# A change to a kernel

A Trainium2 kernel in raw Bass. Each change is traced through the code before it is run; then its result is given, and at the end why.

## The inputs

The reference program's inputs, by name, type and shape:

~~~text
x: float32 [10000, 128]
adj: float32 [10000, 10000]
L0_gnn_item_feat: float32 [10000, 128]
L0_gnn_W_item: float32 [128, 128]
L0_gnn_b_item: float32 [128]
L0_gnn_W_user: float32 [128, 128]
L0_gnn_b_user: float32 [128]
L1_gnn_W: float32 [128, 128]
L1_gnn_a: float32 [256, 1]
~~~

## The kernel

This version passes the check below. Parts that the changes do not touch are left out, as marked.

~~~python
from contextlib import ExitStack
import concourse.bass as bass
from concourse import mybir
ALU = mybir.AluOpType
ACT = mybir.ActivationFunctionType
F32 = mybir.dt.float32
U8 = mybir.dt.uint8
U32 = mybir.dt.uint32
AX_X = mybir.AxisListType.X
P = 128
D = 128
Q = 32
A = P // Q
IB = 512
TPB = IB // P
SB = 2 * IB
SPC = 8
LN_EPS = 1e-5
SLOPE = 0.2
F_CAP = 75.0
LEAST = 1e-37
LOWEST = -3.0e38
def resnorm_two_graph_layers(nc, x, adj, item, w_item, b_item, w_user, b_user, w_att, a_att, out):
    N = x.shape[0]
    NB = N // IB
    TAIL = N - NB * IB
    TG = -(-TAIL // Q)
    TW = TG * Q
    STEPS = -(-N // P)
    WIN = STEPS * Q
    BASE = [0, WIN, 2 * WIN, N - WIN]
    DUP = 3 * WIN - BASE[3]
    NC = -(-STEPS // SPC)
    LS = STEPS - (NC - 1) * SPC
    NP = NB * IB + IB
    HC = NC // 2
    RAW = 5
    HG = IB // Q // 2
    PW = 2 * SPC * Q
    UPB = NC
    HALVES = 2 * NC
    NK = (NB + 1) // 2
    KW = IB + TAIL
    TZ = D + 2
    OD = D + 1
    SG = 4
    SGROUPS = -(-STEPS // SG)
    S1 = 64
    ITEM_GROUPS = [(0,)] + [(c, c + 1) for c in range(1, NC - 1, 2)] + [(NC - 1,)]
    WB = IB // 4
    assert NC % 2 == 0 and NB % 2 == 1 and UPB % RAW == 0 and 0 < DUP < P and TG > HG and NK == NC
    assert TAIL == 2 * P + 16 and S1 % SG == 0 and BASE[3] + S1 * Q <= NB * IB
    def steps_of(c):
        return SPC if c < NC - 1 else LS
    with ExitStack() as ctx:
        def sb(name, shape, dt=F32):
            return ctx.enter_context(nc.sbuf_tensor(name, shape, dt))
        def sem(name):
            return ctx.enter_context(nc.semaphore(name))
        mask_dram = nc.dram_tensor("mask_scratch", [NB + 1, P, NC * WB], U32, kind="Internal").ap()
        x1_dram = nc.dram_tensor("x1_scratch", [NP, D], F32, kind="Internal").ap()
        t_dram = nc.dram_tensor("t_scratch", [1, NP], F32, kind="Internal").ap()
        s_dram = nc.dram_tensor("s_scratch", [1, NP], F32, kind="Internal").ap()
# ... lines 64 to 67 left out
        sums, quot, relu_p, exp_n, x1_in = (area_h[:, 2 * uw + i * SB:2 * uw + (i + 1) * SB] for i in range(5))
# ... lines 69 to 93 left out
        ident = z_right[:, 0:P]
        ones = sb("ones", [P, P])
        drop_last = sb("drop_last", [P, P])
        w_in = sb("w_in", [P, 3, D])
# ... lines 98 to 102 left out
        b_user_col = sb("b_user_col", [P, 1])
        eps_col = sb("eps_col", [P, 1])
        x1_acc = sb("x1_acc", [P, IB])
        x_mean = sb("x_mean", [P, P])
        wh_mean = sb("wh_mean", [P, D])
        ts_col = sb("ts_col", [P, 2, TPB])
        ts_row = sb("ts_row", [2 * TPB, P])
        t_max = sb("t_max", [P, NB + 2])
# ... lines 111 to 115 left out
        a_col = sb("a_col", [P, STEPS])
        ab_col = sb("ab_col", [P, STEPS])
        c_col = sb("c_col", [P, STEPS])
        den = sb("den", [P, 4, 2 * TPB])
        stats = sb("stats", [P, 2 * TPB, 6])
        mv = sb("mv", [P, 2 * TPB, 2])
        std_o = sb("std_o", [P, 2 * TPB])
        rstd_o = sb("rstd_o", [P, 2 * TPB])
        mean_r = sb("mean_r", [P, 2 * TPB])
        banks = [ctx.enter_context(nc.psum_tensor(f"bank{i}", [P, IB], F32)) for i in range(8)]
# ... lines 126 to 130 left out
        acc2 = (banks[0:2], banks[2:4])
        ps_out = banks[4:7]
        ps_top = banks[7]
        ps_last = banks[4:8]
# ... lines 135 to 185 left out
        ab_made = sem("ab_made")
# ... lines 187 to 189 left out
        s_capped = sem("s_capped")
        f_ready = sem("f_ready")
        x1_sum_product = sem("x1_sum_product")
        x1_mean_made = sem("x1_mean_made")
        wh_mean_product = sem("wh_mean_product")
        wh_mean_ready = sem("wh_mean_ready")
        mask_loaded = [sem("mask_loaded0"), sem("mask_loaded1")]
        mask_unpacked = sem("mask_unpacked")
        weights_made = sem("weights_made")
        step_contracted = sem("step_contracted")
        sums_sb = sem("sums_sb")
        out_product = sem("out_product")
        den_sb = sem("den_sb")
        den_steps = sem("den_steps")
        quotients = sem("quotients")
        exp_done = sem("exp_done")
        elu_done = sem("elu_done")
        x1_loaded = sem("x1_loaded")
# ... lines 208 to 212 left out
        rows_ready = sem("rows_ready")
        rows_stored = sem("rows_stored")
        pair_product = sem("pair_product")
        pair_den = sem("pair_den")
        pair_quotient = sem("pair_quotient")
        pair_exp = sem("pair_exp")
        pair_elu = sem("pair_elu")
        pair_residual = sem("pair_residual")
# ... lines 221 to 224 left out
        def blocks(eng, body):
            body(0, 0, IB, True)
            body(1, 1, IB, False)
            body(2, 0, IB, False)
            with eng.Fori(3, NB - 1, 2) as k:
                body(k, 1, IB, False)
                body(k + 1, 0, IB, False)
            body(NB, 1, TW, False)
        def super_blocks(eng, body):
            body(0, 0, SB, True)
            body(1, 1, SB, False)
            with eng.Fori(1, NK // 2 - 1) as half:
                body(2 * half, 0, SB, False)
                body(2 * half + 1, 1, SB, False)
            body(NK - 2, 0, SB, False)
            body(NK - 1, 1, KW, False)
        def is_first(k):
            return isinstance(k, int) and k == 0
        def tiles_of(width):
            return [(t, min(P, width - t * P)) for t in range(-(-width // P))]
        def last_pairs():
            tiles = tiles_of(KW)
            return [(g, tiles[2 * g:2 * g + 2]) for g in range(-(-len(tiles) // 2))]
# ... lines 248 to 312 left out
            def block_loads(k, par, width, first):
                for u in range(UPB):
                    if first and u < RAW:
                        continue
                    if u == 0:
                        load_x(k, width)
                    load_adjacency(sp, k, u, width, (0, 1))
            blocks(sp, block_loads)
            def load_mask(k, par):
                for half in range(2):
                    src = mask_dram[bass.ds(2 * k + half, 1), :, :].rearrange("o p (c w) -> (o p) c w", w=WB)
                    sp.dma_start(packed_in[:, par, :, half * WB:(half + 1) * WB], src).then_inc(mask_loaded[par], 16)
            def load_x1(k):
                if not is_first(k):
                    sp.wait_ge(residual2_added, k)
                sp.dma_start(x1_in.rearrange("p (t d) -> p t d", d=D),
                             x1_dram[bass.ds(k * SB, SB), :].rearrange("(t p) d -> p t d", p=P)).then_inc(x1_loaded, 16)
            def load_t(part):
                lo, hi = (0, S1) if part == 0 else (S1, STEPS)
                for a in range(A):
                    src = t_dram[:, BASE[a] + lo * Q:BASE[a] + hi * Q].rearrange("o (s j) -> (o s) j", j=Q)
                    if part == 0:
                        src = src.rearrange("(b s) j -> s b j", s=Q)
                        dst = t_blocks[a * Q:(a + 1) * Q, 0:S1].rearrange("p (b j) -> p b j", j=Q)
                    else:
                        dst = t_blocks[a * Q:a * Q + hi - lo, S1:S1 + Q]
                    sp.dma_start(dst, src).then_inc(t_loaded[part], 16)
            def load_right(part):
                lo, hi = ((0, S1 // 2), (S1 // 2, S1), (S1, STEPS))[part]
                for a in range(A):
                    rows = x1_dram[BASE[a] + lo * Q:BASE[a] + hi * Q, :]
                    sp.dma_start(awh[a * Q:(a + 1) * Q, lo:hi, :], rows.rearrange("(s j) d -> j s d", j=Q)).then_inc(awh_loaded[part], 16)
# ... lines 345 to 370 left out
            def layer2(k, par, width, first):
                if not (isinstance(k, int) and k >= NK - 1):
                    if not (isinstance(k, int) and k >= NK - 2):
                        sp.wait_ge(mask_unpacked, (k + 1) * NC)
                        load_mask(k + 2, par)
                    load_x1(k + 1)
# ... lines 377 to 413 left out
        def _(pe):
            def item_transposes(c):
                for group, chunks in enumerate(ITEM_GROUPS):
                    if c == chunks[0]:
                        pe.wait_ge(item_loaded[group], 16 * A)
                if c >= 2:
                    pe.wait_ge(item_turned_sb, c - 1)
                order = ident.rearrange("p (a g j) -> p g a j", a=A, j=Q // SPC) if steps_of(c) == SPC else ident
                for s in range(steps_of(c)):
                    to = item_banks[c % 2][s // 4][:, (s % 4) * P:(s % 4 + 1) * P]
                    mm = nc.tensor.transpose(to, h[:, c * SPC + s, :], order)
                mm.then_inc(item_turned, 1)
            def h_products(c):
                n = steps_of(c)
                pe.wait_ge(item_turned_sb, c + 1)
                if c >= 2:
                    pe.wait_ge(h_ready, c - 1)
                for s in range(n):
                    mm = nc.tensor.matmul(h_banks[c % 2][s // 4][:, (s % 4) * D:(s % 4 + 1) * D],
                                          item_t[:, c % 2, s * P:(s + 1) * P], w_t[:, 0, :], start=True, stop=True)
                mm.then_inc(h_product, 1)
# ... lines 435 to 457 left out
            def z_rows(k, width):
                pe.wait_ge(residual_added, k + 1)
                if is_first(k):
                    pe.wait_ge(z_right_made, 1)
                else:
                    pe.wait_ge(x1_rows_ready, k)
                for t, m in tiles_of(width):
                    mm = nc.tensor.matmul(ps_z[t // 2][0:m, (t % 2) * TZ:(t % 2 + 1) * TZ], yz[:, t * P:t * P + m], z_right[:, :],
                                          start=True, stop=True)
                mm.then_inc(z_rows_ready, 1)
            def scores_back(k):
                pe.wait_ge(scores_made, k + 1)
                if not is_first(k):
                    pe.wait_ge(scores_sb, k)
                nc.tensor.transpose(ps_tst[0:2 * TPB, 0:P], ts_col[:, :, :].rearrange("p o t -> p (o t)"), ident).then_inc(scores_turned, 1)
            def contract(k, par, width, first):
                live = width if width == IB else TAIL
                for c in range(NC):
# ... lines 476 to 485 left out
                    for s in range(steps_of(c)):
                        mm = nc.tensor.matmul(acc1[par][:, 0:live], h[:, c * SPC + s, :],
                                              adj_t[:, c % 2, s * width:s * width + live],
                                              start=(c == 0 and s == 0), stop=(c == NC - 1 and s == LS - 1))
                    mm.then_inc(chunk_contracted, 1)
                    if first:
                        weight_products(c)
# ... lines 493 to 500 left out
            pe.wait_ge(top_partial, 1)
            nc.tensor.transpose(ps_top[0:1, 0:P], t_part[:, :], ident).then_inc(top_turned, 1)
            pe.wait_ge(top_found, 1)
            nc.tensor.matmul(ps_top[:, P:P + 1], ones[0:1, :], t_top[0:1, 0:1], start=True, stop=True).then_inc(top_broadcast, 1)
            scores_back(NB)
            def out_products(k, width):
                pe.wait_ge(sums_sb, 2 * (k + 1))
                if not is_first(k):
                    pe.wait_ge(quotients, k)
                for t, m in tiles_of(width):
                    mm = nc.tensor.matmul(ps_out[t // 3][0:m, (t % 3) * OD:(t % 3 + 1) * OD], sums[:, t * P:t * P + m], w_fin[:, :],
                                          start=True, stop=True)
                mm.then_inc(out_product, 1)
            def layer2(k, par, width, first):
                if not (isinstance(k, int) and k < 2):
                    pe.wait_ge(sums_sb, 2 * (k - 1))
                for b in range(STEPS):
                    if first and b % SG == 0:
# ... lines 519 to 526 left out
                    if first and b == 40:
                        pe.wait_ge(x1_summed, NB + 1)
                        for t in range(TPB):
                            mm = nc.tensor.matmul(ps_top[:, 0:P], x1_acc[:, t * P:(t + 1) * P], ones[:, :],
                                                  start=t == 0, stop=t == TPB - 1)
                        mm.then_inc(x1_sum_product, 1)
                    if first and b == 48:
                        pe.wait_ge(x1_mean_made, 1)
                        nc.tensor.matmul(ps_top[:, 2 * P:2 * P + D], x_mean[:, :], w_in[:, 2, :], start=True, stop=True).then_inc(wh_mean_product, 1)
            super_blocks(pe, layer2)
            pe.wait_ge(quotients, NK - 1)
            for g, tiles in last_pairs():
                pe.wait_ge(sums_sb, 2 * NK - 1 if g < 2 else 2 * NK)
                for t, m in tiles:
                    mm = nc.tensor.matmul(ps_last[g][0:m, (t % 2) * OD:(t % 2 + 1) * OD], sums[:, t * P:t * P + m], w_fin[:, :],
                                          start=True, stop=True)
                mm.then_inc(pair_product, 1)
        @block.vector
        def _(dve):
            dve.wait_ge(w_item_turned, 1)
            nc.vector.tensor_copy(w_t[:, 0, :], banks[0][:, 0:D]).then_inc(w_item_turned_sb, 1)
            def half_transposed(k, c, half, width):
                u = 2 * (c // 2) + half
                steps = steps_of(c)
                groups = HG if half == 0 or width == IB else TG - HG
                if c % 2 == 0:
                    dve.wait_ge(adj_loaded[u % RAW], (k * (UPB // RAW) + u // RAW + 1) * (16 * A))
                if half == 0 and not (is_first(k) and c < 2):
                    dve.wait_ge(chunk_contracted, k * NC + c - 1)
                    dve.wait_ge(mask_made, k * NC + c - 1)
                dst = adj_t[:, c % 2, 0:steps * width].rearrange("p (s g i) -> p s g i", s=steps, i=Q)[:, :, half * HG:half * HG + groups, :]
                src = raw[:, u % RAW, 0:groups, (c % 2) * SPC * Q:((c % 2) * SPC + steps) * Q].rearrange("p g (s i) -> p s g i", i=Q)
                nc.vector.transpose(dst, src).then_inc(half_turned, 1)
            def residual(k, width):
                dve.wait_ge(relu_done, k + 1)
                nc.vector.tensor_tensor(yz[:, 0:width], yz[:, 0:width], x_t[:, 0:width], ALU.add).then_inc(residual_added, 1)
            def x_transposed(k, width):
                dve.wait_ge(x_loaded, (4 if width == IB else 8) * 16 + 64 * k)
                if not is_first(k):
                    dve.wait_ge(residual_added, k)
                nc.vector.transpose(x_t[:, 0:width], x_in[:, 0:width]).then_inc(x_turned, 1)
            def z_of(t):
                return ps_z[t // 2], (t % 2) * TZ
            def row_stats1(k, width):
                dve.wait_ge(z_rows_ready, k + 1)
                tiles = tiles_of(width)
                for t, m in tiles:
                    bank, at = z_of(t)
                    last = nc.vector.bn_stats(stats[0:m, t, :], bank[0:m, at:at + D])
                last.then_inc(norm1_stats, 1)
                dve.wait_ge(norm1_stats, k + 1)
                nc.vector.nop(nofuse=True)
                for t, m in tiles:
                    last = nc.vector.bn_aggr(mv[0:m, t, :], stats[0:m, t, :])
                last.then_inc(norm1_moments, 1)
# ... lines 582 to 600 left out
            def normed(k, width):
                if not is_first(k):
                    dve.wait_ge(x1_stored_dram, 16 * k)
                    dve.wait_ge(x1_summed, k)
                for t, m in tiles_of(width):
                    bank, at = z_of(t)
                    last = nc.vector.tensor_scalar(x1_rows[0:m, t, :], bank[0:m, at:at + D], mv[0:m, t, 0:1],
                                                   rstd_o[0:m, t:t + 1], ALU.subtract, ALU.mult)
                last.then_inc(x1_rows_ready, 1)
            def summed(k, width):
                dve.wait_ge(x1_rows_ready, k + 1)
                if width == IB:
                    nc.vector.tensor_tensor(x1_acc[:, :], x1_acc[:, :], x1_rows.rearrange("p t d -> p (t d)"), ALU.add).then_inc(x1_summed, 1)
                else:
                    dve.wait_ge(x1_summed, k)
                    nc.vector.tensor_tensor(x1_acc[:, 0:2 * D], x1_acc[:, 0:2 * D], x1_rows[:, 0:2, :].rearrange("p t d -> p (t d)"), ALU.add)
                    live = TAIL - 2 * P
                    nc.vector.tensor_tensor(x1_acc[0:live, 2 * D:3 * D], x1_acc[0:live, 2 * D:3 * D], x1_rows[0:live, 2, :], ALU.add).then_inc(x1_summed, 1)
            packs = packing[:, :].rearrange("p (s w) -> p s w", w=WB)
            def pack1(k, c, width):
                dve.wait_ge(mask_made, k * NC + c + 1)
                w = width // 4
                m = mask_out[:, c % 2, 0:SPC * width].bitcast(U32).rearrange("p (s w) -> p s w", s=SPC)
                nc.vector.scalar_tensor_tensor(out=packs[:, 0:4, 0:w], in0=m[:, 0:4, :], scalar=4, in1=m[:, 4:8, :],
                                               op0=ALU.logical_shift_left, op1=ALU.bitwise_or).then_inc(packed_to_4, 1)
            def pack2(k, c, width):
                dve.wait_ge(packed_to_4, k * NC + c + 1)
                w = width // 4
                nc.vector.scalar_tensor_tensor(out=packs[:, 4:6, 0:w], in0=packs[:, 0:2, 0:w], scalar=2, in1=packs[:, 2:4, 0:w],
                                               op0=ALU.logical_shift_left, op1=ALU.bitwise_or).then_inc(packed_to_2, 1)
            def pack3(k, c, width):
                dve.wait_ge(packed_to_2, k * NC + c + 1)
                if c % HC == 0 and not is_first(k):
                    dve.wait_ge(masks_stored[c // HC], 16 * k)
                w = width // 4
                at = (c % HC) * WB
                nc.vector.scalar_tensor_tensor(out=packed[:, c // HC, at:at + w], in0=packs[:, 4, 0:w], scalar=1,
                                               in1=packs[:, 5, 0:w], op0=ALU.logical_shift_left, op1=ALU.bitwise_or).then_inc(packed_to_1, 1)
# ... lines 639 to 709 left out
            def capped(k):
                dve.wait_ge(s_loaded[0 if is_first(k) else 1], 16)
                mine = f_row[:, 0:SB] if is_first(k) else f_row[:, bass.ds(k * SB, SB)]
                nc.vector.tensor_scalar(mine, mine, shift[:, 2:3], None, ALU.min).then_inc(s_capped, 1)
            def ab_columns(part):
                lo, hi = (0, S1) if part == 0 else (S1, STEPS)
                dve.wait_ge(columns_made, part + 1)
                nc.vector.tensor_tensor(ab_col[:, lo:hi], a_col[:, lo:hi], bit_inv[:, lo:hi], ALU.mult).then_inc(ab_made, 1)
            dve.wait_ge(shifts_made, 1)
            capped(0)
# ... lines 720 to 723 left out
            summed(NB, TAIL)
            def unpack(k, par, width, c):
                w = width // 4
                n = steps_of(c)
                if c == 0:
                    dve.wait_ge(mask_loaded[par], (k + 1) * 16 if par == 1 else (k + 2) * 16)
                if is_first(k) and c == 0:
                    dve.wait_ge(chunk_contracted, NC * (NB + 1))
                if not (is_first(k) and c < 2):
                    dve.wait_ge(weights_made, k * STEPS + ((c - 1) * SPC if c > 0 else -LS))
                nc.vector.tensor_tensor(unpacked[:, c % 2, 0:n, 0:w], packed_in[:, par, c, None, 0:w].to_broadcast([P, n, w]),
                                        bit_of[:, 0:n, None].to_broadcast([P, n, w]), ALU.bitwise_and).then_inc(mask_unpacked, 1)
            def quotient(k, width):
                nt = len(tiles_of(width))
                dve.wait_ge(den_sb, k + 1)
                nc.vector.tensor_scalar(den[:, 1, 0:nt], den[:, 0, 0:nt], 0.0, None, ALU.is_equal)
                nc.vector.tensor_scalar(den[:, 2, 0:nt], den[:, 0, 0:nt], LEAST, None, ALU.max).then_inc(den_steps, 1)
                dve.wait_ge(den_steps, 3 * k + 1)
                nc.vector.tensor_tensor(den[:, 2, 0:nt], den[:, 1, 0:nt], den[:, 2, 0:nt], ALU.max).then_inc(den_steps, 1)
                dve.wait_ge(den_steps, 3 * k + 2)
                nc.vector.reciprocal(den[:, 3, 0:nt], den[:, 2, 0:nt]).then_inc(den_steps, 1)
                if is_first(k):
                    dve.wait_ge(wh_mean_ready, 1)
                else:
                    dve.wait_ge(rows_ready, k)
                for t, m in tiles_of(width):
                    at = (t % 3) * OD
                    last = nc.vector.scalar_tensor_tensor(out=quot[0:m, t * D:(t + 1) * D], in0=wh_mean[0:m, :], scalar=den[0:m, 1, t:t + 1],
                                                          in1=ps_out[t // 3][0:m, at:at + D], op0=ALU.mult, op1=ALU.add)
                last.then_inc(quotients, 1)
            def row_stats2(k, width):
                w = len(tiles_of(width)) * D
                dve.wait_ge(exp_done, k + 1)
                nc.vector.scalar_tensor_tensor(out=relu_p[:, 0:w], in0=exp_n[:, 0:w], scalar=1.0, in1=relu_p[:, 0:w],
                                               op0=ALU.min, op1=ALU.add).then_inc(elu_done, 1)
                dve.wait_ge(elu_done, k + 1)
                dve.wait_ge(x1_loaded, 16 * (k + 1))
                nc.vector.scalar_tensor_tensor(out=quot[:, 0:w], in0=relu_p[:, 0:w], scalar=-1.0, in1=x1_in[:, 0:w],
                                               op0=ALU.add, op1=ALU.add).then_inc(residual2_added, 1)
                dve.wait_ge(residual2_added, k + 1)
                nc.vector.nop(nofuse=True)
                for t, m in tiles_of(width):
                    last = nc.vector.bn_stats(stats[0:m, t, :], quot[0:m, t * D:(t + 1) * D])
                last.then_inc(norm2_stats, 1)
                dve.wait_ge(norm2_stats, k + 1)
                nc.vector.nop(nofuse=True)
                for t, m in tiles_of(width):
                    last = nc.vector.bn_aggr(mv[0:m, t, :], stats[0:m, t, :])
                last.then_inc(norm2_moments, 1)
            def scales2(k, width):
                nt = len(tiles_of(width))
                dve.wait_ge(norm2_deviations, k + 1)
                nc.vector.reciprocal(rstd_o[:, 0:nt], std_o[:, 0:nt]).then_inc(norm2_steps, 1)
                dve.wait_ge(norm2_steps, 2 * k + 1)
                nc.vector.scalar_tensor_tensor(out=mean_r[:, 0:nt], in0=mv[:, 0:nt, 0:1].rearrange("p t o -> p (t o)"), scalar=-1.0,
                                               in1=rstd_o[:, 0:nt], op0=ALU.mult, op1=ALU.mult).then_inc(norm2_steps, 1)
            def layer2(k, par, width, first):
# ... lines 781 to 784 left out
                for c in range(NC):
# ... lines 786 to 788 left out
                    for n in range(steps_of(c)):
# ... lines 790 to 795 left out
                        nc.vector.scalar_tensor_tensor(out=prob[:, n, 0:width], in0=lhs, scalar=c_col[:, b:b + 1],
                                                       in1=unpacked[:, c % 2, n, 0:width // 4].bitcast(U8),
                                                       op0=ALU.max, op1=ALU.mult).then_inc(weights_made, 1)
                        if n == 2:
                            if c < NC - 1:
# ... lines 801 to 805 left out
                        nc.vector.transpose(t_cols[:, S1:S1 + Q], t_blocks[:, S1:S1 + Q]).then_inc(t_cols_made, 1)
                    if first and c == 4:
                        ab_columns(1)
                    if not first:
                        if c == 2:
                            quotient(k - 1, SB)
                        if c == 4:
                            row_stats2(k - 1, SB)
                        if c == 5:
                            scales2(k - 1, SB)
                    if c == 6 and not (isinstance(k, int) and k == NK - 1):
                        capped(k + 1)
            super_blocks(dve, layer2)
            def last_quotient(g, tiles):
                dve.wait_ge(pair_product, g + 1)
                lo, n = 2 * g, len(tiles)
                d_in = ps_last[g][:, 0:n * OD].rearrange("p (t d) -> p t d", d=OD)[:, :, D:OD]
                nc.vector.tensor_scalar(den[:, 1, lo:lo + n, None], d_in, 0.0, None, ALU.is_equal)
                nc.vector.tensor_scalar(den[:, 2, lo:lo + n, None], d_in, LEAST, None, ALU.max).then_inc(pair_den, 1)
                dve.wait_ge(pair_den, 3 * g + 1)
                nc.vector.tensor_tensor(den[:, 2, lo:lo + n], den[:, 1, lo:lo + n], den[:, 2, lo:lo + n], ALU.max).then_inc(pair_den, 1)
                dve.wait_ge(pair_den, 3 * g + 2)
                nc.vector.reciprocal(den[:, 3, lo:lo + n], den[:, 2, lo:lo + n]).then_inc(pair_den, 1)
                for t, m in tiles:
                    at = (t % 2) * OD
                    last = nc.vector.scalar_tensor_tensor(out=quot[0:m, t * D:(t + 1) * D], in0=wh_mean[0:m, :], scalar=den[0:m, 1, t:t + 1],
                                                          in1=ps_last[g][0:m, at:at + D], op0=ALU.mult, op1=ALU.add)
                last.then_inc(pair_quotient, 1)
            def last_stats(g, tiles):
                mine = slice(2 * g * D, (2 * g + len(tiles)) * D)
                dve.wait_ge(pair_exp, g + 1)
                nc.vector.scalar_tensor_tensor(out=relu_p[:, mine], in0=exp_n[:, mine], scalar=1.0, in1=relu_p[:, mine],
                                               op0=ALU.min, op1=ALU.add).then_inc(pair_elu, 1)
                dve.wait_ge(pair_elu, g + 1)
                nc.vector.scalar_tensor_tensor(out=quot[:, mine], in0=relu_p[:, mine], scalar=-1.0, in1=x1_in[:, mine],
                                               op0=ALU.add, op1=ALU.add).then_inc(pair_residual, 1)
                dve.wait_ge(pair_residual, g + 1)
                nc.vector.nop(nofuse=True)
                for t, m in tiles:
                    last = nc.vector.bn_stats(stats[0:m, t, :], quot[0:m, t * D:(t + 1) * D])
                last.then_inc(pair_stats, 1)
            dve.wait_ge(rows_ready, NK - 1)
            for g, tiles in last_pairs():
                last_quotient(g, tiles)
            dve.wait_ge(x1_loaded, 16 * NK)
            for g, tiles in last_pairs():
                last_stats(g, tiles)
            dve.wait_ge(pair_stats, len(last_pairs()))
            nc.vector.nop(nofuse=True)
            for t, m in tiles_of(KW):
                last = nc.vector.bn_aggr(mv[0:m, t, :], stats[0:m, t, :])
            last.then_inc(norm2_moments, 1)
            scales2(NK - 1, KW)
            dve.wait_ge(norm2_steps, 2 * NK)
            dve.wait_ge(rows_stored, 32 * (NK - 1))
            nc.vector.nop(nofuse=True)
            for t, m in tiles_of(KW)[0:4]:
# ... lines 863 to 866 left out
        def _(act):
# ... lines 868 to 885 left out
            def mask_chunk(k, c, width):
                act.wait_ge(half_turned, k * HALVES + 2 * c + 2)
                if not (is_first(k) and c < 2):
                    act.wait_ge(packed_to_4, k * NC + c - 1)
                w = steps_of(c) * width
                nc.scalar.activation(mask_out[:, c % 2, 0:w], adj_t[:, c % 2, 0:w], ACT.Sign).then_inc(mask_made, 1)
            def store_masks(k, half):
                act.wait_ge(packed_to_1, k * NC + (half + 1) * HC)
                act.dma_start(mask_dram[bass.ds(k, 1), :, half * HC * WB:(half + 1) * HC * WB].rearrange("o p w -> (o p) w"),
                              packed[:, half, :]).then_inc(masks_stored[half], 16)
            def loads_ahead(k, c, nxt):
                for u in (c + RAW - 1, c + RAW):
                    if u < UPB:
                        load_adjacency(act, k, u, IB if nxt else TW, (2, 3))
                    elif nxt:
                        load_adjacency(act, k + 1, u - UPB, nxt, (2, 3))
            def relu(k, par, width):
                act.wait_ge(chunk_contracted, NC * (k + 1))
                if not is_first(k):
                    act.wait_ge(z_rows_ready, k)
                nc.scalar.activation(yz[:, 0:width], acc1[par][:, 0:width], ACT.Relu, bias=b_user_col[:, 0:1]).then_inc(relu_done, 1)
            def deviations(k, width):
                nt = len(tiles_of(width))
                act.wait_ge(norm1_moments, k + 1)
                if not is_first(k):
                    act.wait_ge(norm1_reciprocals, k)
                nc.scalar.activation(std_o[:, 0:nt], mv[:, 0:nt, 1:2].rearrange("p t o -> p (t o)"), ACT.Sqrt,
                                     bias=eps_col[:, 0:1]).then_inc(norm1_deviations, 1)
            def x1_stored(k):
                act.wait_ge(x1_rows_ready, k + 1)
                act.dma_start(x1_dram[bass.ds(k * IB, IB), :].rearrange("(t p) d -> p t d", p=P), x1_rows).then_inc(x1_stored_dram, 16)
            def scores_out(k):
                act.wait_ge(scores_turned, k + 1)
                if not is_first(k):
                    act.wait_ge(t_stored_dram, 16 * k)
                    act.wait_ge(s_stored_dram, 16 * k)
                nc.scalar.copy(ts_row[:, :], ps_tst[0:2 * TPB, 0:P]).then_inc(scores_sb, 1)
                act.wait_ge(scores_sb, k + 1)
                act.dma_start(t_dram[:, bass.ds(k * IB, IB)].rearrange("o (t p) -> (o t) p", p=P), ts_row[0:TPB, :]).then_inc(t_stored_dram, 16)
                act.dma_start(s_dram[:, bass.ds(k * IB, IB)].rearrange("o (t p) -> (o t) p", p=P), ts_row[TPB:2 * TPB, :]).then_inc(s_stored_dram, 16)
# ... lines 926 to 955 left out
            def columns(part):
                lo, hi = (0, S1) if part == 0 else (S1, STEPS)
                act.wait_ge(t_cols_made, part + 1)
                t = t_cols[:, lo:hi]
                nc.scalar.activation(a_col[:, lo:hi], t, ACT.Exp, bias=shift[:, 0:1])
                nc.scalar.activation(c_col[:, lo:hi], t, ACT.Exp, bias=shift[:, 1:2], scale=-(1.0 - SLOPE)).then_inc(columns_made, 1)
            def f_part(k):
                act.wait_ge(s_capped, k + 1)
                mine = f_row[:, 0:SB] if is_first(k) else f_row[:, bass.ds(k * SB, SB)]
                nc.scalar.activation(mine, mine, ACT.Exp, bias=shift[:, 1:2], scale=1.0 - SLOPE).then_inc(f_ready, 1)
            def right_factors(lo, hi):
                for g in range(lo // SG, -(-hi // SG)):
                    n = min(hi, (g + 1) * SG)
                    for b in range(g * SG, n):
                        nc.scalar.activation(awh[:, b, 0:D - 1], awh[:, b, 0:D - 1], ACT.Copy, scale=ab_col[:, b:b + 1])
                    nc.scalar.copy(awh[:, g * SG:n, D - 1:D], ab_col[:, g * SG:n, None]).then_inc(right_ready, 1)
            act.wait_ge(shifts_made, 1)
            columns(0)
            f_part(0)
            act.wait_ge(ab_made, 1)
            act.wait_ge(awh_loaded[0], 16 * A)
            right_factors(0, SG)
# ... lines 978 to 981 left out
            act.wait_ge(awh_loaded[1], 16 * A)
            right_factors(S1 // 2, S1)
            columns(1)
            act.wait_ge(x1_sum_product, 1)
            nc.scalar.activation(x_mean[:, :], ps_top[:, 0:P], ACT.Copy, scale=1.0 / N).then_inc(x1_mean_made, 1)
            act.wait_ge(wh_mean_product, 1)
            nc.scalar.copy(wh_mean[:, :], ps_top[:, 2 * P:2 * P + D]).then_inc(wh_mean_ready, 1)
            act.wait_ge(ab_made, 2)
            act.wait_ge(awh_loaded[2], 16 * A)
            right_factors(S1, STEPS)
            f_part(1)
            def layer2(k, par, width, first):
                nt = len(tiles_of(width))
                w = nt * D
                act.wait_ge(step_contracted, STEPS * (k + 1))
                if not first:
                    act.wait_ge(out_product, k)
                nc.scalar.copy(sums[:, 0:IB], acc2[par][0][:, 0:IB]).then_inc(sums_sb, 1)
                nc.scalar.copy(sums[:, IB:width], acc2[par][1][:, 0:width - IB]).then_inc(sums_sb, 1)
                if isinstance(k, int) and k == NK - 1:
                    return
                act.wait_ge(out_product, k + 1)
                if not first:
                    act.wait_ge(den_steps, 3 * k)
                for q in range(-(-nt // 3)):
                    m = min(3, nt - 3 * q)
                    last = nc.scalar.copy(den[:, 0, 3 * q:3 * q + m, None],
                                          ps_out[q][:, 0:m * OD].rearrange("p (t d) -> p t d", d=OD)[:, :, D:OD])
                last.then_inc(den_sb, 1)
                act.wait_ge(quotients, k + 1)
                act.wait_ge(den_steps, 3 * k + 3)
                if not first:
                    act.wait_ge(residual2_added, k)
                for t, m in tiles_of(width):
                    mine = slice(t * D, (t + 1) * D)
                    nc.scalar.activation(relu_p[0:m, mine], quot[0:m, mine], ACT.Relu, scale=den[0:m, 3, t:t + 1])
                for t, m in tiles_of(width):
                    mine = slice(t * D, (t + 1) * D)
                    last = nc.scalar.activation(exp_n[0:m, mine], quot[0:m, mine], ACT.Exp, scale=den[0:m, 3, t:t + 1])
                last.then_inc(exp_done, 1)
                act.wait_ge(norm2_moments, k + 1)
                if not first:
                    act.wait_ge(norm2_steps, 2 * k)
                nc.scalar.activation(std_o[:, 0:nt], mv[:, 0:nt, 1:2].rearrange("p t o -> p (t o)"), ACT.Sqrt,
                                     bias=eps_col[:, 0:1]).then_inc(norm2_deviations, 1)
                act.wait_ge(norm2_steps, 2 * k + 2)
                if not first:
                    act.wait_ge(rows_stored, 32 * k)
                for t, m in tiles_of(width):
                    last = nc.scalar.activation(o_out[0:m, t, :], quot[0:m, t * D:(t + 1) * D], ACT.Identity, bias=mean_r[0:m, t:t + 1],
                                                scale=rstd_o[0:m, t:t + 1])
                last.then_inc(rows_ready, 1)
                act.wait_ge(rows_ready, k + 1)
                rows = out[bass.ds(k * SB, SB), :].rearrange("(t p) d -> p t d", p=P)
                for t in (0, TPB):
                    act.dma_start(rows[:, t:t + TPB, :], o_out[:, t:t + TPB, :]).then_inc(rows_stored, 16)
                if not (isinstance(k, int) and k >= NK - 2):
                    f_part(k + 2)
            super_blocks(act, layer2)
            nc.scalar.activation(table_warm[:, 1:2], eps_col[:, :], ACT.Exp)
            for g, tiles in last_pairs():
                act.wait_ge(pair_quotient, g + 1)
                for t, m in tiles:
                    mine = slice(t * D, (t + 1) * D)
                    nc.scalar.activation(relu_p[0:m, mine], quot[0:m, mine], ACT.Relu, scale=den[0:m, 3, t:t + 1])
                    last = nc.scalar.activation(exp_n[0:m, mine], quot[0:m, mine], ACT.Exp, scale=den[0:m, 3, t:t + 1])
                last.then_inc(pair_exp, 1)
            nc.scalar.activation(table_warm[:, 2:3], eps_col[:, :], ACT.Sqrt)
            nt = len(tiles_of(KW))
            act.wait_ge(norm2_moments, NK)
            act.wait_ge(norm2_steps, 2 * (NK - 1))
            nc.scalar.activation(std_o[:, 0:nt], mv[:, 0:nt, 1:2].rearrange("p t o -> p (t o)"), ACT.Sqrt,
                                 bias=eps_col[:, 0:1]).then_inc(norm2_deviations, 1)
            act.wait_ge(rows_stored, 32 * (NK - 1))
            act.wait_ge(norm2_steps, 2 * NK)
            for t, m in tiles_of(KW)[4:]:
                last = nc.scalar.activation(o_out[0:m, t, :], quot[0:m, t * D:(t + 1) * D], ACT.Identity, bias=mean_r[0:m, t:t + 1],
# ... lines 1059 to 1061 left out
            act.wait_ge(pair_rows, 1)
            act.dma_start(out[lo + 4 * P:lo + full * P, :].rearrange("(t p) d -> p t d", p=P), o_out[:, 4:full, :]).then_inc(rows_stored, 16)
            act.dma_start(out[lo + full * P:N, :], o_out[0:N - lo - full * P, full, :]).then_inc(rows_stored, 16)
            act.wait_ge(rows_stored, 32 * NK + 16)
_INS = ['x', 'adj', 'L0_gnn_item_feat', 'L0_gnn_W_item', 'L0_gnn_b_item', 'L0_gnn_W_user', 'L0_gnn_b_user', 'L1_gnn_W', 'L1_gnn_a']
def kernel(**inputs):
# ... lines 1068 to 1073 left out
    for name in _INS:
        a = _np.ascontiguousarray(inputs[name])
        arrays[f"in_{name}_dram"] = a
        args.append(nc.dram_tensor(f"in_{name}_dram", a.shape, _mybir.dt.from_np(a.dtype), kind="ExternalInput").ap())
    out = nc.dram_tensor("out_0_dram", inputs['x'].shape, _mybir.dt.float32, kind="ExternalOutput").ap()
# ... lines 1079 to 1082 left out
~~~

## The check

Each version is built for the chip and then run in the instruction-level simulator with its race detector on. The run must end, and the outputs must be finite and agree with the reference within bounds. A version can fail by a data race, a semaphore race, a deadlock, NaN or inf, wrong values, a read of memory that it has not written, or a refusal by the build. The simulator fills memory that was never written with NaN and refuses most reads of bytes that still belong to an earlier tile.

## Change 1, to the kernel above

~~~diff
--- before.py
+++ after.py
@@ -18,7 +18,7 @@
 LN_EPS = 1e-5
 SLOPE = 0.2
 F_CAP = 75.0
-LEAST = 1e-37
+EMPTY = 1e-18
 LOWEST = -3.0e38
 def resnorm_two_graph_layers(nc, x, adj, item, w_item, b_item, w_user, b_user, w_att, a_att, out):
     N = x.shape[0]
@@ -46,6 +46,7 @@
     SG = 4
     SGROUPS = -(-STEPS // SG)
     S1 = 64
+    ACT_PAIRS = 2
     ITEM_GROUPS = [(0,)] + [(c, c + 1) for c in range(1, NC - 1, 2)] + [(NC - 1,)]
     WB = IB // 4
     assert NC % 2 == 0 and NB % 2 == 1 and UPB % RAW == 0 and 0 < DUP < P and TG > HG and NK == NC
@@ -103,8 +104,9 @@
         b_user_col = sb("b_user_col", [P, 1])
         eps_col = sb("eps_col", [P, 1])
         x1_acc = sb("x1_acc", [P, IB])
-        x_mean = sb("x_mean", [P, P])
-        wh_mean = sb("wh_mean", [P, D])
+        not_last = sb("not_last", [P, 1])
+        empty_part = sb("empty_part", [P, 1])
+        empty_sums = sb("empty_sums", [P, 1])
         ts_col = sb("ts_col", [P, 2, TPB])
         ts_row = sb("ts_row", [2 * TPB, P])
         t_max = sb("t_max", [P, NB + 2])
@@ -116,7 +118,7 @@
         a_col = sb("a_col", [P, STEPS])
         ab_col = sb("ab_col", [P, STEPS])
         c_col = sb("c_col", [P, STEPS])
-        den = sb("den", [P, 4, 2 * TPB])
+        den_inv = sb("den_inv", [P, 2 * TPB])
         stats = sb("stats", [P, 2 * TPB, 6])
         mv = sb("mv", [P, 2 * TPB, 2])
         std_o = sb("std_o", [P, 2 * TPB])
@@ -190,18 +192,15 @@
         s_capped = sem("s_capped")
         f_ready = sem("f_ready")
         x1_sum_product = sem("x1_sum_product")
-        x1_mean_made = sem("x1_mean_made")
-        wh_mean_product = sem("wh_mean_product")
-        wh_mean_ready = sem("wh_mean_ready")
+        empty_steps = sem("empty_steps")
+        empty_made = sem("empty_made")
         mask_loaded = [sem("mask_loaded0"), sem("mask_loaded1")]
         mask_unpacked = sem("mask_unpacked")
         weights_made = sem("weights_made")
         step_contracted = sem("step_contracted")
         sums_sb = sem("sums_sb")
         out_product = sem("out_product")
-        den_sb = sem("den_sb")
-        den_steps = sem("den_steps")
-        quotients = sem("quotients")
+        reciprocals = sem("reciprocals")
         exp_done = sem("exp_done")
         elu_done = sem("elu_done")
         x1_loaded = sem("x1_loaded")
@@ -213,8 +212,8 @@
         rows_ready = sem("rows_ready")
         rows_stored = sem("rows_stored")
         pair_product = sem("pair_product")
-        pair_den = sem("pair_den")
-        pair_quotient = sem("pair_quotient")
+        pair_reciprocal = sem("pair_reciprocal")
+        pair_relu = sem("pair_relu")
         pair_exp = sem("pair_exp")
         pair_elu = sem("pair_elu")
         pair_residual = sem("pair_residual")
@@ -506,7 +505,7 @@
             def out_products(k, width):
                 pe.wait_ge(sums_sb, 2 * (k + 1))
                 if not is_first(k):
-                    pe.wait_ge(quotients, k)
+                    pe.wait_ge(exp_done, k)
                 for t, m in tiles_of(width):
                     mm = nc.tensor.matmul(ps_out[t // 3][0:m, (t % 3) * OD:(t % 3 + 1) * OD], sums[:, t * P:t * P + m], w_fin[:, :],
                                           start=True, stop=True)
@@ -527,14 +526,11 @@
                     if first and b == 40:
                         pe.wait_ge(x1_summed, NB + 1)
                         for t in range(TPB):
-                            mm = nc.tensor.matmul(ps_top[:, 0:P], x1_acc[:, t * P:(t + 1) * P], ones[:, :],
+                            mm = nc.tensor.matmul(ps_top[:, 0:1], x1_acc[:, t * P:(t + 1) * P], ones[:, 0:1],
                                                   start=t == 0, stop=t == TPB - 1)
                         mm.then_inc(x1_sum_product, 1)
-                    if first and b == 48:
-                        pe.wait_ge(x1_mean_made, 1)
-                        nc.tensor.matmul(ps_top[:, 2 * P:2 * P + D], x_mean[:, :], w_in[:, 2, :], start=True, stop=True).then_inc(wh_mean_product, 1)
             super_blocks(pe, layer2)
-            pe.wait_ge(quotients, NK - 1)
+            pe.wait_ge(exp_done, NK - 1)
             for g, tiles in last_pairs():
                 pe.wait_ge(sums_sb, 2 * NK - 1 if g < 2 else 2 * NK)
                 for t, m in tiles:
@@ -733,24 +729,24 @@
                     dve.wait_ge(weights_made, k * STEPS + ((c - 1) * SPC if c > 0 else -LS))
                 nc.vector.tensor_tensor(unpacked[:, c % 2, 0:n, 0:w], packed_in[:, par, c, None, 0:w].to_broadcast([P, n, w]),
                                         bit_of[:, 0:n, None].to_broadcast([P, n, w]), ALU.bitwise_and).then_inc(mask_unpacked, 1)
-            def quotient(k, width):
+            def empty_rows():
+                dve.wait_ge(x1_sum_product, 1)
+                nc.vector.tensor_scalar(not_last[:, :], ident[:, P - 1:P], -1.0, 1.0, ALU.mult, ALU.add).then_inc(empty_steps, 1)
+                dve.wait_ge(empty_steps, 1)
+                nc.vector.scalar_tensor_tensor(out=empty_part[:, :], in0=ps_top[:, 0:1], scalar=EMPTY / N, in1=not_last[:, :],
+                                               op0=ALU.mult, op1=ALU.mult).then_inc(empty_steps, 1)
+                dve.wait_ge(empty_steps, 2)
+                nc.vector.scalar_tensor_tensor(out=empty_sums[:, :], in0=ident[:, P - 1:P], scalar=EMPTY, in1=empty_part[:, :],
+                                               op0=ALU.mult, op1=ALU.add).then_inc(empty_made, 1)
+            def denominators(bank, n):
+                return bank[:, 0:n * OD].rearrange("p (t d) -> p t d", d=OD)[:, :, D:OD]
+            def reciprocals_of(k, width):
                 nt = len(tiles_of(width))
-                dve.wait_ge(den_sb, k + 1)
-                nc.vector.tensor_scalar(den[:, 1, 0:nt], den[:, 0, 0:nt], 0.0, None, ALU.is_equal)
-                nc.vector.tensor_scalar(den[:, 2, 0:nt], den[:, 0, 0:nt], LEAST, None, ALU.max).then_inc(den_steps, 1)
-                dve.wait_ge(den_steps, 3 * k + 1)
-                nc.vector.tensor_tensor(den[:, 2, 0:nt], den[:, 1, 0:nt], den[:, 2, 0:nt], ALU.max).then_inc(den_steps, 1)
-                dve.wait_ge(den_steps, 3 * k + 2)
-                nc.vector.reciprocal(den[:, 3, 0:nt], den[:, 2, 0:nt]).then_inc(den_steps, 1)
-                if is_first(k):
-                    dve.wait_ge(wh_mean_ready, 1)
-                else:
-                    dve.wait_ge(rows_ready, k)
-                for t, m in tiles_of(width):
-                    at = (t % 3) * OD
-                    last = nc.vector.scalar_tensor_tensor(out=quot[0:m, t * D:(t + 1) * D], in0=wh_mean[0:m, :], scalar=den[0:m, 1, t:t + 1],
-                                                          in1=ps_out[t // 3][0:m, at:at + D], op0=ALU.mult, op1=ALU.add)
-                last.then_inc(quotients, 1)
+                dve.wait_ge(out_product, k + 1)
+                for q in range(-(-nt // 3)):
+                    m = min(3, nt - 3 * q)
+                    last = nc.vector.reciprocal(den_inv[:, 3 * q:3 * q + m, None], denominators(ps_out[q], m))
+                last.then_inc(reciprocals, 1)
             def row_stats2(k, width):
                 w = len(tiles_of(width)) * D
                 dve.wait_ge(exp_done, k + 1)
@@ -806,9 +802,11 @@
                         nc.vector.transpose(t_cols[:, S1:S1 + Q], t_blocks[:, S1:S1 + Q]).then_inc(t_cols_made, 1)
                     if first and c == 4:
                         ab_columns(1)
+                    if first and c == 7:
+                        empty_rows()
                     if not first:
                         if c == 2:
-                            quotient(k - 1, SB)
+                            reciprocals_of(k - 1, SB)
                         if c == 4:
                             row_stats2(k - 1, SB)
                         if c == 5:
@@ -816,24 +814,22 @@
                     if c == 6 and not (isinstance(k, int) and k == NK - 1):
                         capped(k + 1)
             super_blocks(dve, layer2)
-            def last_quotient(g, tiles):
+            def last_reciprocal(g, tiles):
                 dve.wait_ge(pair_product, g + 1)
                 lo, n = 2 * g, len(tiles)
-                d_in = ps_last[g][:, 0:n * OD].rearrange("p (t d) -> p t d", d=OD)[:, :, D:OD]
-                nc.vector.tensor_scalar(den[:, 1, lo:lo + n, None], d_in, 0.0, None, ALU.is_equal)
-                nc.vector.tensor_scalar(den[:, 2, lo:lo + n, None], d_in, LEAST, None, ALU.max).then_inc(pair_den, 1)
-                dve.wait_ge(pair_den, 3 * g + 1)
-                nc.vector.tensor_tensor(den[:, 2, lo:lo + n], den[:, 1, lo:lo + n], den[:, 2, lo:lo + n], ALU.max).then_inc(pair_den, 1)
-                dve.wait_ge(pair_den, 3 * g + 2)
-                nc.vector.reciprocal(den[:, 3, lo:lo + n], den[:, 2, lo:lo + n]).then_inc(pair_den, 1)
-                for t, m in tiles:
-                    at = (t % 2) * OD
-                    last = nc.vector.scalar_tensor_tensor(out=quot[0:m, t * D:(t + 1) * D], in0=wh_mean[0:m, :], scalar=den[0:m, 1, t:t + 1],
-                                                          in1=ps_last[g][0:m, at:at + D], op0=ALU.mult, op1=ALU.add)
-                last.then_inc(pair_quotient, 1)
+                nc.vector.reciprocal(den_inv[:, lo:lo + n, None], denominators(ps_last[g], n)).then_inc(pair_reciprocal, 1)
+            def last_relu(g, tiles):
+                lo, n, m = 2 * g, len(tiles), tiles[-1][1]
+                sums_in = ps_last[g][0:m, 0:n * OD].rearrange("p (t d) -> p t d", d=OD)[:, :, 0:D]
+                dve.wait_ge(pair_reciprocal, g + 1)
+                nc.vector.scalar_tensor_tensor(out=relu_p[0:m, lo * D:(lo + n) * D].rearrange("p (t d) -> p t d", d=D), in0=sums_in, scalar=0.0,
+                                               in1=den_inv[0:m, lo:lo + n, None].to_broadcast([m, n, D]),
+                                               op0=ALU.max, op1=ALU.mult).then_inc(pair_relu, 1)
             def last_stats(g, tiles):
                 mine = slice(2 * g * D, (2 * g + len(tiles)) * D)
                 dve.wait_ge(pair_exp, g + 1)
+                if g >= ACT_PAIRS:
+                    dve.wait_ge(pair_relu, g - ACT_PAIRS + 1)
                 nc.vector.scalar_tensor_tensor(out=relu_p[:, mine], in0=exp_n[:, mine], scalar=1.0, in1=relu_p[:, mine],
                                                op0=ALU.min, op1=ALU.add).then_inc(pair_elu, 1)
                 dve.wait_ge(pair_elu, g + 1)
@@ -844,10 +840,12 @@
                 for t, m in tiles:
                     last = nc.vector.bn_stats(stats[0:m, t, :], quot[0:m, t * D:(t + 1) * D])
                 last.then_inc(pair_stats, 1)
+            for g, tiles in last_pairs():
+                last_reciprocal(g, tiles)
+                if g >= ACT_PAIRS:
+                    last_relu(g, tiles)
+            dve.wait_ge(x1_loaded, 16 * NK)
             dve.wait_ge(rows_ready, NK - 1)
-            for g, tiles in last_pairs():
-                last_quotient(g, tiles)
-            dve.wait_ge(x1_loaded, 16 * NK)
             for g, tiles in last_pairs():
                 last_stats(g, tiles)
             dve.wait_ge(pair_stats, len(last_pairs()))
@@ -982,11 +980,6 @@
             act.wait_ge(awh_loaded[1], 16 * A)
             right_factors(S1 // 2, S1)
             columns(1)
-            act.wait_ge(x1_sum_product, 1)
-            nc.scalar.activation(x_mean[:, :], ps_top[:, 0:P], ACT.Copy, scale=1.0 / N).then_inc(x1_mean_made, 1)
-            act.wait_ge(wh_mean_product, 1)
-            nc.scalar.copy(wh_mean[:, :], ps_top[:, 2 * P:2 * P + D]).then_inc(wh_mean_ready, 1)
-            act.wait_ge(ab_made, 2)
             act.wait_ge(awh_loaded[2], 16 * A)
             right_factors(S1, STEPS)
             f_part(1)
@@ -996,28 +989,22 @@
                 act.wait_ge(step_contracted, STEPS * (k + 1))
                 if not first:
                     act.wait_ge(out_product, k)
-                nc.scalar.copy(sums[:, 0:IB], acc2[par][0][:, 0:IB]).then_inc(sums_sb, 1)
-                nc.scalar.copy(sums[:, IB:width], acc2[par][1][:, 0:width - IB]).then_inc(sums_sb, 1)
+                if first:
+                    act.wait_ge(empty_made, 1)
+                nc.scalar.activation(sums[:, 0:IB], acc2[par][0][:, 0:IB], ACT.Identity, bias=empty_sums[:, 0:1]).then_inc(sums_sb, 1)
+                nc.scalar.activation(sums[:, IB:width], acc2[par][1][:, 0:width - IB], ACT.Identity,
+                                     bias=empty_sums[:, 0:1]).then_inc(sums_sb, 1)
                 if isinstance(k, int) and k == NK - 1:
                     return
-                act.wait_ge(out_product, k + 1)
-                if not first:
-                    act.wait_ge(den_steps, 3 * k)
-                for q in range(-(-nt // 3)):
-                    m = min(3, nt - 3 * q)
-                    last = nc.scalar.copy(den[:, 0, 3 * q:3 * q + m, None],
-                                          ps_out[q][:, 0:m * OD].rearrange("p (t d) -> p t d", d=OD)[:, :, D:OD])
-                last.then_inc(den_sb, 1)
-                act.wait_ge(quotients, k + 1)
-                act.wait_ge(den_steps, 3 * k + 3)
+                act.wait_ge(reciprocals, k + 1)
                 if not first:
                     act.wait_ge(residual2_added, k)
                 for t, m in tiles_of(width):
-                    mine = slice(t * D, (t + 1) * D)
-                    nc.scalar.activation(relu_p[0:m, mine], quot[0:m, mine], ACT.Relu, scale=den[0:m, 3, t:t + 1])
+                    mine, sums_in = slice(t * D, (t + 1) * D), ps_out[t // 3][0:m, (t % 3) * OD:(t % 3) * OD + D]
+                    nc.scalar.activation(relu_p[0:m, mine], sums_in, ACT.Relu, scale=den_inv[0:m, t:t + 1])
                 for t, m in tiles_of(width):
-                    mine = slice(t * D, (t + 1) * D)
-                    last = nc.scalar.activation(exp_n[0:m, mine], quot[0:m, mine], ACT.Exp, scale=den[0:m, 3, t:t + 1])
+                    mine, sums_in = slice(t * D, (t + 1) * D), ps_out[t // 3][0:m, (t % 3) * OD:(t % 3) * OD + D]
+                    last = nc.scalar.activation(exp_n[0:m, mine], sums_in, ACT.Exp, scale=den_inv[0:m, t:t + 1])
                 last.then_inc(exp_done, 1)
                 act.wait_ge(norm2_moments, k + 1)
                 if not first:
@@ -1040,11 +1027,12 @@
             super_blocks(act, layer2)
             nc.scalar.activation(table_warm[:, 1:2], eps_col[:, :], ACT.Exp)
             for g, tiles in last_pairs():
-                act.wait_ge(pair_quotient, g + 1)
+                act.wait_ge(pair_reciprocal, g + 1)
                 for t, m in tiles:
-                    mine = slice(t * D, (t + 1) * D)
-                    nc.scalar.activation(relu_p[0:m, mine], quot[0:m, mine], ACT.Relu, scale=den[0:m, 3, t:t + 1])
-                    last = nc.scalar.activation(exp_n[0:m, mine], quot[0:m, mine], ACT.Exp, scale=den[0:m, 3, t:t + 1])
+                    mine, sums_in = slice(t * D, (t + 1) * D), ps_last[g][0:m, (t % 2) * OD:(t % 2) * OD + D]
+                    if g < ACT_PAIRS:
+                        nc.scalar.activation(relu_p[0:m, mine], sums_in, ACT.Relu, scale=den_inv[0:m, t:t + 1])
+                    last = nc.scalar.activation(exp_n[0:m, mine], sums_in, ACT.Exp, scale=den_inv[0:m, t:t + 1])
                 last.then_inc(pair_exp, 1)
             nc.scalar.activation(table_warm[:, 2:3], eps_col[:, :], ACT.Sqrt)
             nt = len(tiles_of(KW))
~~~

### Trace

1. Hunks in order.
- Constants: `LEAST` becomes `EMPTY = 1e-18`, and `ACT_PAIRS = 2` is added.
- Buffers: `x_mean`, `wh_mean` and `den` go. `not_last`, `empty_part`, `empty_sums` and `den_inv` come.
- Semaphores: the mean, `den_*`, `quotients`, `pair_den` and `pair_quotient` ones go. `empty_steps`, `empty_made`, `reciprocals`, `pair_reciprocal` and `pair_relu` come.
- PE: `out_products` waits on `exp_done`. The x1 sum is one column of `ps_top`. The product at b == 48 is gone.
- DVE: `empty_rows` runs at c == 7, `reciprocals_of` at c == 2, and the tail uses `last_reciprocal` and `last_relu`. The `rows_ready` wait moves.
- ACT before layer 2: five lines go, namely two waits on PE, two copies, and `act.wait_ge(ab_made, 2)`.
- ACT in layer 2: `sums` is copied with a bias. Relu and Exp read PSUM directly, scaled by `den_inv`.

2. Sizes. The asserts fix NC even, a multiple of 5, with NK = NC. NC = 10 gives NB = 19, N = 9728 + 272 = 10000, STEPS = 79, LS = 7, KW = 784 and seven tail tiles, the last of 16 rows. SBUF shrinks, so no space sum is needed.

3. PE at b == 40. It waits `x1_summed` NB + 1, which `summed(NB, TAIL)` raises before layer 2 on DVE. Four matmuls [128,128] by `ones[:, 0:1]` form one group in bank 7, with start only at t = 0. The contents are the per-feature sums as a column. The earlier reader of `ps_top` (the top value) lies before `shifts_made`. This part is consistent.

4. Can `empty_rows` deadlock? DVE reaches it after the weights of c = 7, that is 64 steps, so the weights for b = 40 exist. PE also needs the right factors for b up to 40, the last of them from `right_factors(S1 // 2, S1)`, which precede anything ACT asks of `empty_made`. ACT waits `empty_made` only after `step_contracted` 79. DVE does not need `sums_sb` inside block 0 in any printed line. No cycle is visible.

5. Values of `empty_rows`. `not_last` is 1 - e127. `empty_part` is sum * 1e-18/N, zero on partition 127. `empty_sums` adds 1e-18 at partition 127. Is that the denominator row? `awh[:, g * SG:n, D - 1:D]` is set to `ab_col`, so row 127 of the accumulator holds the denominators. An empty row therefore gives mean over one, as before. Each step waits on the previous one through `empty_steps` 1 and 2. The scalar_tensor_tensor has a single PSUM input, which is legal. 1e-22 is a normal fp32 number.

6. `den_inv` reuse. `reciprocals_of(k)` waits `out_product` k + 1, which PE gives only after `exp_done` k, so block k - 1's Relu and Exp have read it. The same wait protects `ps_out`: k = 0 none, k = 1 waits 1, k = 9 tail waits `exp_done` 9. ACT waits `reciprocals` k + 1 before reading `den_inv`. Closed.

7. `quot` lost its `rows_ready` wait in the loop. `row_stats2(k)` writes `quot` after `exp_done` k + 1. ACT itself waited `rows_ready` k at the end of block k - 1 before issuing those Exps. So Identity's reads are finished. For the tail, `rows_ready` NK - 1 = 9 stands before `last_stats`. Closed by `act.wait_ge(rows_ready, k + 1)`.

8. `relu_p` in the tail. ACT writes tiles 0 to 3 and `pair_exp` covers them. DVE writes tiles 4 to 6, and `last_stats` waits `pair_relu` 1 and 2 for g = 2 and 3. Former readers ended with `residual2_added`, waited by DVE in `row_stats2`. For g = 3, m = 16 and shapes are [16,1,128] against a broadcast [16,1,128]; for g = 2, [128,2,128]. Both are legal. The reciprocal of g = 3 reads all 128 partitions of bank 7 column 128, and `top_broadcast` wrote that column in full earlier. Rows above 16 go unused.

9. In the tail, `last_relu(2)` on DVE and the Exp of g = 2 on ACT both read bank 6, and nothing after `pair_reciprocal` 3 orders them. The Trainium skill's PSUM page says that two engines reading one bank and quadrant together collide. ACT must first do eight activations of g = 0 and 1, so actual overlap depends on timing. It stays open as a possible conflict, also for bank 7.

10. The removed ACT block. The waits that went are `x1_sum_product` 1, `wh_mean_product` 1 and `ab_made` 2. The first now lives on DVE. The second has no product left. The third guarded what? `ab_columns(1)` on DVE does `nc.vector.tensor_tensor(ab_col[:, lo:hi], ...)` for columns 64 to 78 and raises `ab_made` to 2. `right_factors(S1, STEPS)` on ACT reads `ab_col[:, b:b + 1]` for those same b as scale, and again in the copy into column D - 1.

11. Does another line carry the order? ACT now runs `columns(1)`, then `act.wait_ge(awh_loaded[2], 16 * A)`, then the reads. `columns(1)` waits `t_cols_made` 2, raised by DVE before `ab_columns(1)`. DVE's `ab_columns(1)` must itself wait `columns_made` 2, which ACT raises at the end of `columns(1)`. So the write can begin only after ACT has passed that point. `awh_loaded[2]` comes from `load_right(2)`, a load of x1 rows into `awh`; its call site is left out, but neither its source nor target involves `ab_col`. `act.wait_ge(ab_made, 1)` is met by part 0, on other columns. `f_part(1)` with `s_capped` 2 stands after the reads. Nothing printed orders the write before the read.

12. Real order. DVE writes these columns only after the weights of c = 4, some 40 steps of 1024 elements. ACT has its factors and `columns(1)` to do and no wait on that write, so it can read before the write. It would then take unwritten bytes, which are NaN, into `awh` steps 64 to 78. The unordered pair exists on every schedule; the NaN depends on which side comes first. Before the change, the deleted `ab_made` 2 closed exactly this.

13. Other places. `sums` is rewritten after `out_product` k. The bias `empty_sums` is waited once by ACT and never rewritten. `den_inv` in the tail follows `exp_done` 9. All hold.

14. Weighing: the certain fault is the unordered write and read of `ab_col[:, 64:79]` between DVE and ACT, and it comes early in layer 2. The bank 6 and 7 reads are only possible and come later. A NaN or unwritten-read report is the competing label for the same fault. The forecast is that the race detector stops the kernel at `ab_col`.

Verdict before the run: it fails with a data race (chance of passing: 4 in 100).

### Result

The version read memory that it had not written, or went out of bounds.

~~~text
RuntimeError: Attempt to read data for sbuf tensor ab_col (id: 41) accessed memory that's uninitialized
~~~

## Trying a fix

Steps 10 to 12 found this: the uninitialized `ab_col` of the message is columns 64 to 78, read by `right_factors(S1, STEPS)` with no order after `ab_columns(1)`. The repair must make ACT wait for `ab_made` 2 before that read; no other printed read lost its wait.

~~~diff
--- before.py
+++ after.py
@@ -981,4 +981,5 @@
             right_factors(S1 // 2, S1)
             columns(1)
+            act.wait_ge(ab_made, 2)
             act.wait_ge(awh_loaded[2], 16 * A)
             right_factors(S1, STEPS)
~~~

DVE raises `ab_made` to 2 on the instruction that writes columns 64 to 78, so the reads now follow it. `columns(1)` precedes the wait and gives DVE `columns_made` 2, and the earlier factors let PE reach b = 63, so no cycle shows. The remaining risks were hidden by the early stop: shared reads of banks 6 and 7 in the tail, and the accuracy of the 1e-18 bias. Both look smaller than the fault that is closed. Chance of passing: 88 in 100.

The patched version failed with a data race.

~~~text
PsumBankConflict: PSUM bank conflict (core 0): Activation READ(bank6) and the earlier DVE READ(bank6) both use PSUM bank 6, partitions 0-31, and nothing orders them: the earlier instruction is DVE instruction #2529 and engine Activation is only synchronized with DVE instructions through #2528. Two engines may not access one 2048-byte PSUM bank within the same 32-partition quadrant at the same time, reads included and whether or not their bytes overlap (here partitions 0-127 on DVE and 0-127 on Activation): the bank is one single-ported RAM per partition and the hardware does not arbitrate. On trn2 the NEFF runs to completion and NRT reports TRAINIUM_NC_ERROR_TYPE_PSUM_COLLISION (NRT_EXEC_COMPLETED_WITH_ERR, code 1004), a colliding read can return corrupted data and a colliding Activation or DVE write is mostly dropped; measured for every pairing of a PE write, an Activation read or write and a DVE read or write in one block, clean across quadrants and across banks. Order the two with a semaphore wait, or put them on different banks. (neuron-cc's scheduler fences such pairs, in a pass
~~~

### A second try, on top of the first

The first fault is gone: the `ab_col` read no longer stops the run, and a fault it hid, left open in step 9, now shows. In the tail DVE runs `last_reciprocal(2)` and then `last_relu(2)`, both reading `ps_last[2]`, bank 6. ACT waits only `pair_reciprocal` 3 before the Exps of that bank, which fits the message: ordered through DVE #2528, unordered against #2529. Pair 3 has the same shape on bank 7. For `g >= ACT_PAIRS` ACT must wait for `pair_relu` `g - ACT_PAIRS + 1`. The opposite order would hold DVE's ReLU behind the Exps; this one needs only DVE, which issues it before its waits on `rows_ready` and `pair_exp`. Pairs 0 and 1 have no DVE ReLU, and in the loop ACT waits `reciprocals` before reading the banks.

~~~diff
--- before.py
+++ after.py
@@ -1030,4 +1030,6 @@
             for g, tiles in last_pairs():
                 act.wait_ge(pair_reciprocal, g + 1)
+                if g >= ACT_PAIRS:
+                    act.wait_ge(pair_relu, g - ACT_PAIRS + 1)
                 for t, m in tiles:
                     mine, sums_in = slice(t * D, (t + 1) * D), ps_last[g][0:m, (t % 2) * OD:(t % 2) * OD + D]
~~~

`pair_relu` 1 and 2 are raised by the DVE instructions that read banks 6 and 7, and DVE touches neither bank afterwards, so both conflicts close. No cycle arises: those instructions wait only for `pair_reciprocal`, whose products need `exp_done` 9 and the `sums` copies, all issued by ACT earlier. What remains is the output comparison, with 1e-18 added to each denominator, and a possible conflict in left-out lines. Neither looks likely. Chance of passing: 90 in 100.

The patched version passed the check.

The run confirms that the two waits together are enough; the patched version was not run on a chip. The second patch cures the bank conflict and takes no part of the change away. It gives up the overlap of DVE's ReLU and ACT's Exp on one bank, in pairs 2 and 3. Raising `ACT_PAIRS` to 4 would also remove DVE's ReLU reads, but would undo that split. The second wait was not tested alone.

## Why change 1 failed

Two rules decide the case. By the Trainium skill's architecture page, engines run in parallel and synchronise only through semaphores, so a read on ACT needs a wait on DVE's write. The deleted `act.wait_ge(ab_made, 2)` gave that order before the change.

The second rule is in the conflict message and on the Trainium skill's PSUM page: two engines may not use one bank and quadrant at once, even when both only read. Before the change, the tail's ReLU and Exp both ran on ACT and read `quot` in SBUF. DVE read the banks, and `pair_quotient` came after its last read of each pair's bank. In pairs 2 and 3 the change made both engines read the bank after `pair_reciprocal`, which is raised before `last_relu`.

A chip has the same missing order in the failing version and could scale steps 64 to 78 by stale bytes. Which side wins there was not run.

The trace in hindsight. Steps 10 to 12 found the first fault, but step 14 chose the wrong label. It forecast a race report and called the unwritten read only "the competing label". Steps 11 and 12 already held most of what decides it: DVE's write waits for `c == 4` and for ACT's own `columns_made` 2, while ACT meets only a load wait in between. If ACT comes first, this simulator refuses the read of unwritten bytes at the read itself. Step 12's "which are NaN, into `awh`" took the value to be carried onward, whereas the read was refused.

Step 9 named the second fault, and the first try's run reported it once the earlier stop was gone. The step and the weighing in step 14 held it to be only possible because the overlap "depends on timing". The check needs no overlap: an unordered pair on one bank and quadrant is enough. The first try's forecast repeated that weighing when it called the shared reads a smaller risk and left them unmended. The patched version orders them in both pairs.

To carry over. When a block of waits and copies is removed with the feature it served, check for each wait in it which later instruction on that engine still reads what it guarded. If the reader can come first and the bytes were never written, expect this simulator, for most reads of SBUF, to report an unwritten read when it does, and not a race. When a change makes two engines read one PSUM bank in the same 32-partition quadrant, order the reads or put them on different banks; do not leave them to timing.
